# A change to a kernel

A Trainium2 kernel in Tile. Each change is traced through the code before it is run; then its result is given, and at the end why.

## The inputs

From the reference program:

~~~python
kernel_name = 'mk_cond_seq_d1_seqx_r2_a9e13e'
_drawn_inputs = setup_inputs
def setup_inputs(seed: int=0):
    np.random.seed(seed)
    _w = jnp.asarray
    def _rec_inputs():
        import jax
        import jax.numpy as jnp
        _rk = jax.random.key(seed)
        x = 7.22e-05 + 1 * jax.random.normal(jax.random.fold_in(_rk, 1), (2, 2048, 512), jnp.float32)
        _lenS = 2048 - jax.random.randint(jax.random.fold_in(_rk, 7), (2,), 0, max(1, 2048 // 4) + 1, jnp.int32)
        _lenS2 = 2048 - jax.random.randint(jax.random.fold_in(_rk, 8), (2,), 0, max(1, 2048 // 4) + 1, jnp.int32)
        cond_1024 = 0.0061147 + 1.02565 * jax.random.normal(jax.random.fold_in(_rk, 11), (2, 512), jnp.float32)
        return (x, cond_1024)
    x, cond_1024 = _rec_inputs()
    def _L0_cond_setup():
        import jax, jax.numpy as jnp
        import numpy as np
        DIM = 512
        FF_MULT = 2
        EPS = 1e-06
        def _ln(x):
            mu = jnp.mean(x, axis=-1, keepdims=True)
            var = jnp.mean(jnp.square(x - mu), axis=-1, keepdims=True)
            return (x - mu) * jax.lax.rsqrt(var + EPS)
        key = jax.random.key(seed)
        ks = jax.random.split(key, 12)
        b, n, d = (4, 1024, DIM)
        h = FF_MULT * d
        s = lambda fan_in: 1.0 / np.sqrt(fan_in)
        return {'x': jax.random.normal(ks[0], (b, n, d), jnp.float32), 't': jax.random.normal(ks[1], (b, d), jnp.float32), 'ada_w': jax.random.normal(ks[2], (d, 6 * d), jnp.float32) * s(d), 'ada_b': jnp.zeros((6 * d,), jnp.float32), 'ssm_w1': jax.random.normal(ks[3], (d, d), jnp.float32) * s(d), 'ssm_b1': jnp.zeros((d,), jnp.float32), 'ssm_w2': jax.random.normal(ks[4], (d, d), jnp.float32) * s(d), 'ssm_b2': jnp.zeros((d,), jnp.float32), 'ff_w1': jax.random.normal(ks[5], (d, h), jnp.float32) * s(d), 'ff_b1': jnp.zeros((h,), jnp.float32), 'ff_w2': jax.random.normal(ks[6], (h, d), jnp.float32) * s(h), 'ff_b2': jnp.zeros((d,), jnp.float32)}
    _L0_cond_all = _L0_cond_setup()
    _L0_cond_in = {k: v for k, v in _L0_cond_all.items() if k in ('ada_w', 'ada_b', 'ssm_w1', 'ssm_b1', 'ssm_w2', 'ssm_b2', 'ff_w1', 'ff_b1', 'ff_w2', 'ff_b2')}
    del _L0_cond_all
    return {'x': x, 'cond_1024': cond_1024, 'L0_cond_ada_w': _L0_cond_in['ada_w'], 'L0_cond_ada_b': _L0_cond_in['ada_b'], 'L0_cond_ssm_w1': _L0_cond_in['ssm_w1'], 'L0_cond_ssm_b1': _L0_cond_in['ssm_b1'], 'L0_cond_ssm_w2': _L0_cond_in['ssm_w2'], 'L0_cond_ssm_b2': _L0_cond_in['ssm_b2'], 'L0_cond_ff_w1': _L0_cond_in['ff_w1'], 'L0_cond_ff_b1': _L0_cond_in['ff_b1'], 'L0_cond_ff_w2': _L0_cond_in['ff_w2'], 'L0_cond_ff_b2': _L0_cond_in['ff_b2']}
def setup_inputs(seed=0):
    import zlib
    import numpy as np
    out = dict(_drawn_inputs(seed))
    spreads = {'L0_cond_ada_b': (0.0, 0.1),
     'L0_cond_ssm_b1': (0.0, 0.1),
     'L0_cond_ssm_b2': (0.0, 0.1),
     'L0_cond_ff_b1': (0.0, 0.1),
     'L0_cond_ff_b2': (0.0, 0.1)}
    factors = {}
    for name, (base, spread) in spreads.items():
        noise = np.random.default_rng([zlib.crc32(name.encode()), seed]).standard_normal(out[name].shape)
        drawn = base * np.exp(spread * noise) if base else spread * noise
        out[name] = jnp.asarray(drawn.astype(out[name].dtype))
    for name, factor in factors.items():
        out[name] = (out[name] * factor).astype(out[name].dtype)
    return out
~~~

## The kernel

This version passes the check below.

~~~python
from contextlib import ExitStack
import concourse.bass as bass
import concourse.tile as tile
from concourse import mybir
from concourse._compat import with_exitstack
from concourse.masks import make_identity
F32 = mybir.dt.float32
AF = mybir.ActivationFunctionType
ALU = mybir.AluOpType
EPS = 1e-06
@with_exitstack
def kernel_body(
    ctx: ExitStack,
    tc: tile.TileContext,
    x: bass.AP,
    cond: bass.AP,
    ada_w: bass.AP,
    ada_b: bass.AP,
    w1: bass.AP,
    b1: bass.AP,
    w2: bass.AP,
    b2: bass.AP,
    fw1: bass.AP,
    fb1: bass.AP,
    fw2: bass.AP,
    fb2: bass.AP,
    out: bass.AP,
):
    nc = tc.nc
    P = 128
    B, N, D = x.shape
    H = fw1.shape[1]
    KD = D // P
    KH = H // P
    C = 4
    TB = C * P
    NBLK = B * N // TB
    PER_B = N // TB
    NADA = ada_w.shape[1] // D
    const = ctx.enter_context(tc.tile_pool(name="const", bufs=1))
    adap = ctx.enter_context(tc.tile_pool(name="ada", bufs=4))
    xp = ctx.enter_context(tc.tile_pool(name="x", bufs=4))
    work = ctx.enter_context(tc.tile_pool(name="work", bufs=1))
    small = ctx.enter_context(tc.tile_pool(name="small", bufs=3))
    ps_t = ctx.enter_context(tc.tile_pool(name="ps_t", bufs=2, space=bass.MemoryType.PSUM))
    ps_h = ctx.enter_context(tc.tile_pool(name="ps_h", bufs=3, space=bass.MemoryType.PSUM))
    ps_o = ctx.enter_context(tc.tile_pool(name="ps_o", bufs=3, space=bass.MemoryType.PSUM))
    x_blk = x.flatten_outer_dims().rearrange("(i p c) d -> i p c d", p=P, c=C)
    out_blk = out.flatten_outer_dims().rearrange("(i p c) d -> i p c d", p=P, c=C)
    R_COND, R_ADA = 0, B * KD
    R_B1 = R_ADA + NADA * KD
    R_FB1 = R_B1 + KD
    ROWS = R_FB1 + KH
    rows = const.tile([ROWS, P], F32, tag="rows", name="rows")
    nc.sync.dma_start(out=rows[R_COND:R_ADA, :], in_=cond.rearrange("b (k p) -> (b k) p", p=P))
    nc.sync.dma_start(out=rows[R_ADA:R_B1, :], in_=ada_b.rearrange("(k p) -> k p", p=P))
    nc.sync.dma_start(out=rows[R_B1:R_FB1, :], in_=b1.rearrange("(k p) -> k p", p=P))
    nc.sync.dma_start(out=rows[R_FB1:ROWS, :], in_=fb1.rearrange("(k p) -> k p", p=P))
    xs = {}
    def load_x(i):
        xs[i] = xp.tile([P, C, D], F32, tag="x", name=f"x_{i}")
        nc.sync.dma_start(out=xs[i], in_=x_blk[i])
    ada = {}
    def load_ada(g):
        ada[g] = adap.tile([P, KD, D], F32, tag="ada", name=f"ada_{g}")
        nc.sync.dma_start(
            out=ada[g], in_=ada_w[:, g * D : (g + 1) * D].rearrange("(k p) n -> p k n", p=P)
        )
    def load_w(name, w):
        t = const.tile([P, w.shape[0] // P, w.shape[1]], F32, tag=name, name=name)
        nc.sync.dma_start(out=t, in_=w.rearrange("(k p) n -> p k n", p=P))
        return t
    def load_row(name, row):
        t = const.tile([P, D], F32, tag=name, name=name)
        nc.sync.dma_start(out=t, in_=row.unsqueeze(0).to_broadcast([P, D]))
        return t
    load_x(0)
    load_ada(0)
    load_ada(1)
    w1_sb = load_w("w1", w1)
    load_ada(2)
    gb_bc = {2: load_row("gb_msa", ada_b[2 * D : 3 * D])}
    w2_sb = load_w("w2", w2)
    b2_bc = load_row("b2_bc", b2)
    load_x(1)
    load_ada(3)
    fw1_sb = load_w("fw1", fw1)
    load_ada(4)
    load_ada(5)
    gb_bc[5] = load_row("gb_mlp", ada_b[5 * D : 6 * D])
    fw2_sb = load_w("fw2", fw2)
    fb2_bc = load_row("fb2_bc", fb2)
    load_x(2)
    ident = const.tile([P, P], F32, tag="ident", name="ident")
    make_identity(nc, ident)
    colsT = const.tile([P, ROWS], F32, tag="colsT", name="colsT")
    pt = ps_t.tile([P, 512], F32, tag="t", name="rowsT")
    nc.tensor.transpose(pt[:, :ROWS], rows, ident[:ROWS, :ROWS])
    nc.vector.tensor_copy(colsT, pt[:, :ROWS])
    b1T = colsT[:, R_B1:R_FB1]
    fb1T = colsT[:, R_FB1:ROWS]
    siluT = const.tile([P, KD, B], F32, tag="siluT", name="siluT")
    nc.scalar.activation(
        siluT.rearrange("p k b -> p b k"),
        colsT[:, R_COND:R_ADA].rearrange("p (b k) -> p b k", b=B),
        AF.Silu,
    )
    silu_bc = const.tile([P, KD * B, P], F32, tag="silu_bc", name="silu_bc")
    nc.vector.tensor_copy(
        silu_bc,
        siluT.rearrange("p k b -> p (k b)").unsqueeze(2).to_broadcast([P, KD * B, P]),
    )
    def modulation(g0):
        m = const.tile([P, 2 * KD, B], F32, tag=f"mod_{g0}", name=f"mod_{g0}")
        pm = ps_t.tile([P, 512], F32, tag="t", name=f"pmod_{g0}")
        pv = pm[:, : 2 * KD * B].rearrange("p (j b) -> p j b", b=B)
        for j in range(2 * KD):
            g, n = g0 + j // KD, j % KD
            for k in range(KD):
                nc.tensor.matmul(
                    pv[:, j, :],
                    ada[g][:, k, n * P : (n + 1) * P],
                    siluT[:, k, :],
                    start=(k == 0),
                    stop=(k == KD - 1),
                )
        bias = colsT[:, R_ADA + g0 * KD : R_ADA + (g0 + 2) * KD]
        nc.vector.tensor_tensor(
            m, pv, bias.unsqueeze(2).to_broadcast([P, 2 * KD, B]), ALU.add
        )
        nc.vector.tensor_scalar(m[:, KD:, :], m[:, KD:, :], 1.0, None, ALU.add)
        return m
    def gates(g):
        found = []
        for b in range(B):
            pg = ps_o.tile([P, D], F32, tag="o", name=f"pgate_{g}_{b}")
            for k in range(KD):
                nc.tensor.matmul(
                    pg, silu_bc[:, k * B + b, :], ada[g][:, k, :], start=(k == 0), stop=(k == KD - 1)
                )
            t = const.tile([P, D], F32, tag=f"gate_{g}_{b}", name=f"gate_{g}_{b}")
            nc.vector.tensor_tensor(t, pg, gb_bc[g], ALU.add)
            found.append(t)
        return found
    def norm(i, which):
        xt = xs[i]
        st = small.tile([P, C, nc.vector.BN_STATS_DIM], F32, tag="st", name=f"st{which}_{i}")
        mv = small.tile([P, C, nc.vector.BN_AGGR_DIM], F32, tag="mv", name=f"mv{which}_{i}")
        for c in range(C):
            nc.vector.bn_stats(st[:, c, :], xt[:, c, :])
            nc.vector.bn_aggr(mv[:, c, :], st[:, c, :])
        ve = small.tile([P, C], F32, tag="ve", name=f"ve{which}_{i}")
        nc.vector.tensor_scalar(ve, mv[:, :, 1], EPS, None, ALU.add)
        sd = small.tile([P, C], F32, tag="sd", name=f"sd{which}_{i}")
        nc.scalar.activation(sd, ve, AF.Sqrt)
        r = small.tile([P, C], F32, tag="r", name=f"r{which}_{i}")
        nc.vector.reciprocal(r, sd)
        e = small.tile([P, C], F32, tag="e", name=f"e{which}_{i}")
        nc.vector.tensor_tensor(e, r, r, ALU.mult)
        nc.vector.tensor_tensor(e, e, ve, ALU.mult)
        nc.vector.tensor_scalar(e, e, -0.5, 1.5, ALU.mult, ALU.add)
        rstd = small.tile([P, C], F32, tag="rstd", name=f"rstd{which}_{i}")
        nc.vector.tensor_tensor(rstd, r, e, ALU.mult)
        xn = work.tile([P, C, D], F32, tag="xn", name=f"xn{which}_{i}", bufs=2)
        for c in range(C):
            nc.vector.tensor_scalar(
                xn[:, c, :], xt[:, c, :], mv[:, c, 0:1], rstd[:, c : c + 1], ALU.subtract, ALU.mult
            )
        return xn
    def modulated(i, which, xn, mod):
        b = i // PER_B
        nT = work.tile([P, KD, TB], F32, tag=f"nT{which}", name=f"nT{which}_{i}")
        for k in range(KD):
            pt = ps_t.tile([P, TB], F32, tag="t", name=f"pt{which}_{i}_{k}")
            for c in range(C):
                nc.tensor.transpose(
                    pt[:, c * P : (c + 1) * P], xn[:, c, k * P : (k + 1) * P], ident
                )
            shift, scale = mod[:, k, b : b + 1], mod[:, KD + k, b : b + 1]
            if k % 2 == 0:
                nc.vector.tensor_scalar(nT[:, k, :], pt, scale, shift, ALU.mult, ALU.add)
            else:
                nc.scalar.activation(nT[:, k, :], pt, AF.Identity, bias=shift, scale=scale)
        return nT
    def hidden(i, which, nT, w, bT, func):
        K = w.shape[2] // P
        hT = work.tile([P, K, TB], F32, tag=f"hT{which}", name=f"hT{which}_{i}")
        for m in range(K):
            ph = ps_h.tile([P, TB], F32, tag="h", name=f"ph{which}_{i}_{m}")
            for k in range(KD):
                nc.tensor.matmul(
                    ph, w[:, k, m * P : (m + 1) * P], nT[:, k, :], start=(k == 0), stop=(k == KD - 1)
                )
            nc.scalar.activation(hT[:, m, :], ph, func, bias=bT[:, m : m + 1])
        return hT
    def residual(i, which, hT, w, b_bc, gate, slots, add):
        K = w.shape[1]
        for c in slots:
            po = ps_o.tile([P, D], F32, tag="o", name=f"po{which}_{i}_{c}")
            for k in range(K):
                nc.tensor.matmul(
                    po, hT[:, k, c * P : (c + 1) * P], w[:, k, :], start=(k == 0), stop=(k == K - 1)
                )
            t = work.tile([P, D], F32, tag="res", name=f"res{which}_{i}_{c}", bufs=3)
            nc.vector.tensor_tensor(t, po, b_bc, ALU.add)
            nc.gpsimd.tensor_tensor(t, t, gate[i // PER_B], ALU.mult)
            add.tensor_tensor(xs[i][:, c, :], xs[i][:, c, :], t, ALU.add)
    def store(i, half):
        s = slice(half * C // 2, (half + 1) * C // 2)
        nc.sync.dma_start(out=out_blk[i][:, s, :], in_=xs[i][:, s, :])
    mod_msa = modulation(0)
    n1 = modulated(0, 1, norm(0, 1), mod_msa)
    n2 = mod_mlp = gate_msa = gate_mlp = None
    for i in range(-1, NBLK):
        nxt, h1 = i + 1 < NBLK, None
        if i >= 0 and i + 3 < NBLK:
            load_x(i + 3)
        if nxt:
            h1 = hidden(i + 1, 1, n1, w1_sb, b1T, AF.Gelu)
        if gate_msa is None:
            gate_msa = gates(2)
        if i >= 0:
            h2 = hidden(i, 2, n2, fw1_sb, fb1T, AF.Gelu_apprx_tanh)
        if nxt:
            residual(i + 1, 1, h1, w2_sb, b2_bc, gate_msa, range(C), nc.vector)
            xn2 = norm(i + 1, 2)
        if i + 2 < NBLK:
            xn1 = norm(i + 2, 1)
        if mod_mlp is None:
            mod_mlp = modulation(3)
            gate_mlp = gates(5)
        if i >= 0:
            residual(i, 2, h2, fw2_sb, fb2_bc, gate_mlp, range(C // 2), nc.gpsimd)
            store(i, 0)
        if i + 2 < NBLK:
            n1 = modulated(i + 2, 1, xn1, mod_msa)
        if i >= 0:
            residual(i, 2, h2, fw2_sb, fb2_bc, gate_mlp, range(C // 2, C), nc.gpsimd)
            store(i, 1)
        if nxt:
            n2 = modulated(i + 1, 2, xn2, mod_mlp)
_INS = [
    "x",
    "cond_1024",
    "L0_cond_ada_w",
    "L0_cond_ada_b",
    "L0_cond_ssm_w1",
    "L0_cond_ssm_b1",
    "L0_cond_ssm_w2",
    "L0_cond_ssm_b2",
    "L0_cond_ff_w1",
    "L0_cond_ff_b1",
    "L0_cond_ff_w2",
    "L0_cond_ff_b2",
]
_OUTS = [((2, 2048, 512), "float32")]
def kernel(**inputs):
    import numpy as _np
    import concourse.bacc as _bacc
    import concourse.tile as _tile
    from concourse import mybir as _mybir
    from concourse.bass_utils import run_bass_kernel_spmd as _run
    nc = _bacc.Bacc("TRN2", target_bir_lowering=False, num_devices=1)
    arrays, args = {}, []
    for name in _INS:
        a = _np.ascontiguousarray(inputs[name])
        arrays[f"in_{name}_dram"] = a
        args.append(
            nc.dram_tensor(
                f"in_{name}_dram", a.shape, _mybir.dt.from_np(a.dtype), kind="ExternalInput"
            ).ap()
        )
    for i, (shape, dtype) in enumerate(_OUTS):
        dt = _mybir.dt.from_np(_np.dtype(dtype))
        args.append(nc.dram_tensor(f"out_{i}_dram", shape, dt, kind="ExternalOutput").ap())
    with _tile.TileContext(nc) as tc:
        kernel_body(tc, *args)
    r = _run(nc, [arrays], core_ids=[0])
    got = tuple(r.results[0][f"out_{i}_dram"] for i in range(len(_OUTS)))
    return got[0]
~~~

## The check

Each version is built for the chip and then run in the instruction-level simulator with its race detector on. The run must end, and the outputs must be finite and agree with the reference within bounds. A version can fail by a data race, a semaphore race, a deadlock, NaN or inf, wrong values, a read of memory that it has not written, or a refusal by the build. The simulator fills memory that was never written with NaN and refuses most reads of bytes that still belong to an earlier tile. Tile gives a tile its slot at its first write; tiles of one tag take their slots in the order in which the code first writes them, while other ready work may be reordered; a deadlock over slots is found when the kernel is built.

## Change 1, to the kernel above

~~~diff
--- before.py
+++ after.py
@@ -34,17 +34,18 @@
     KH = H // P
     C = 4
     TB = C * P
+    HT = TB // 2
     NBLK = B * N // TB
     PER_B = N // TB
     NADA = ada_w.shape[1] // D
     const = ctx.enter_context(tc.tile_pool(name="const", bufs=1))
-    adap = ctx.enter_context(tc.tile_pool(name="ada", bufs=4))
-    xp = ctx.enter_context(tc.tile_pool(name="x", bufs=4))
+    big = ctx.enter_context(tc.tile_pool(name="big", bufs=8))
+    sums = ctx.enter_context(tc.tile_pool(name="sums", bufs=5))
     work = ctx.enter_context(tc.tile_pool(name="work", bufs=1))
     small = ctx.enter_context(tc.tile_pool(name="small", bufs=3))
     ps_t = ctx.enter_context(tc.tile_pool(name="ps_t", bufs=2, space=bass.MemoryType.PSUM))
-    ps_h = ctx.enter_context(tc.tile_pool(name="ps_h", bufs=3, space=bass.MemoryType.PSUM))
-    ps_o = ctx.enter_context(tc.tile_pool(name="ps_o", bufs=3, space=bass.MemoryType.PSUM))
+    ps_g = ctx.enter_context(tc.tile_pool(name="ps_g", bufs=2, space=bass.MemoryType.PSUM))
+    ctx.enter_context(tc.manual_schedule(engines={mybir.EngineType.PE}))
     x_blk = x.flatten_outer_dims().rearrange("(i p c) d -> i p c d", p=P, c=C)
     out_blk = out.flatten_outer_dims().rearrange("(i p c) d -> i p c d", p=P, c=C)
     R_COND, R_ADA = 0, B * KD
@@ -56,22 +57,24 @@
     nc.sync.dma_start(out=rows[R_ADA:R_B1, :], in_=ada_b.rearrange("(k p) -> k p", p=P))
     nc.sync.dma_start(out=rows[R_B1:R_FB1, :], in_=b1.rearrange("(k p) -> k p", p=P))
     nc.sync.dma_start(out=rows[R_FB1:ROWS, :], in_=fb1.rearrange("(k p) -> k p", p=P))
+    def big_tile(name):
+        return big.tile([P, KD, D], F32, tag="big", name=name)
     xs = {}
     def load_x(i):
-        xs[i] = xp.tile([P, C, D], F32, tag="x", name=f"x_{i}")
+        xs[i] = big_tile(f"x_{i}")
         nc.sync.dma_start(out=xs[i], in_=x_blk[i])
     ada = {}
     def load_ada(g):
-        ada[g] = adap.tile([P, KD, D], F32, tag="ada", name=f"ada_{g}")
+        ada[g] = big_tile(f"ada_{g}")
         nc.sync.dma_start(
             out=ada[g], in_=ada_w[:, g * D : (g + 1) * D].rearrange("(k p) n -> p k n", p=P)
         )
-    def load_w(name, w):
-        t = const.tile([P, w.shape[0] // P, w.shape[1]], F32, tag=name, name=name)
+    def load_w(name, w, t=None):
+        if t is None:
+            t = const.tile([P, w.shape[0] // P, w.shape[1]], F32, tag=name, name=name)
         nc.sync.dma_start(out=t, in_=w.rearrange("(k p) n -> p k n", p=P))
         return t
-    def load_row(name, row):
-        t = const.tile([P, D], F32, tag=name, name=name)
+    def load_row(t, row):
         nc.sync.dma_start(out=t, in_=row.unsqueeze(0).to_broadcast([P, D]))
         return t
     load_x(0)
@@ -79,18 +82,18 @@
     load_ada(1)
     w1_sb = load_w("w1", w1)
     load_ada(2)
-    gb_bc = {2: load_row("gb_msa", ada_b[2 * D : 3 * D])}
+    brows = big_tile("brows")
+    gb_bc = {2: load_row(brows[:, 0, :], ada_b[2 * D : 3 * D])}
     w2_sb = load_w("w2", w2)
-    b2_bc = load_row("b2_bc", b2)
+    b2_bc = load_row(brows[:, 1, :], b2)
     load_x(1)
     load_ada(3)
     fw1_sb = load_w("fw1", fw1)
     load_ada(4)
     load_ada(5)
-    gb_bc[5] = load_row("gb_mlp", ada_b[5 * D : 6 * D])
+    gb_bc[5] = load_row(brows[:, 2, :], ada_b[5 * D : 6 * D])
     fw2_sb = load_w("fw2", fw2)
-    fb2_bc = load_row("fb2_bc", fb2)
-    load_x(2)
+    fb2_bc = load_row(brows[:, 3, :], fb2)
     ident = const.tile([P, P], F32, tag="ident", name="ident")
     make_identity(nc, ident)
     colsT = const.tile([P, ROWS], F32, tag="colsT", name="colsT")
@@ -105,7 +108,7 @@
         colsT[:, R_COND:R_ADA].rearrange("p (b k) -> p b k", b=B),
         AF.Silu,
     )
-    silu_bc = const.tile([P, KD * B, P], F32, tag="silu_bc", name="silu_bc")
+    silu_bc = sums.tile([P, KD * B, P], F32, tag="s", name="silu_bc")
     nc.vector.tensor_copy(
         silu_bc,
         siluT.rearrange("p k b -> p (k b)").unsqueeze(2).to_broadcast([P, KD * B, P]),
@@ -133,15 +136,81 @@
     def gates(g):
         found = []
         for b in range(B):
-            pg = ps_o.tile([P, D], F32, tag="o", name=f"pgate_{g}_{b}")
+            pg = ps_g.tile([P, D], F32, tag="x", name=f"pgate_{g}_{b}")
             for k in range(KD):
                 nc.tensor.matmul(
                     pg, silu_bc[:, k * B + b, :], ada[g][:, k, :], start=(k == 0), stop=(k == KD - 1)
                 )
-            t = const.tile([P, D], F32, tag=f"gate_{g}_{b}", name=f"gate_{g}_{b}")
+            t = work.tile([P, D], F32, tag="gate", name=f"gate_{g}_{b}", bufs=3)
             nc.vector.tensor_tensor(t, pg, gb_bc[g], ALU.add)
             found.append(t)
         return found
+    def quarters(lo, hi, a, b):
+        return {"11": lo[:, :, a], "12": hi[:, :, a], "21": lo[:, :, b], "22": hi[:, :, b]}
+    def sums_of_first(q, s, eng, eng2=None):
+        eng2 = eng2 or eng
+        eng.tensor_tensor(s[1], q["11"], q["21"], ALU.subtract)
+        eng.tensor_tensor(q["21"], q["21"], q["22"], ALU.add)
+        eng2.tensor_tensor(s[0], q["21"], q["11"], ALU.subtract)
+        eng2.tensor_tensor(s[2], q["12"], s[0], ALU.subtract)
+    def sums_of_second(q, s, eng, eng2=None):
+        eng2 = eng2 or eng
+        eng.tensor_tensor(s[1], q["22"], q["12"], ALU.subtract)
+        eng.tensor_tensor(q["12"], q["12"], q["11"], ALU.subtract)
+        eng2.tensor_tensor(s[0], q["22"], q["12"], ALU.subtract)
+        eng2.tensor_tensor(s[2], q["21"], s[0], ALU.subtract)
+    def first_operands(q, s):
+        return {"P1": q["11"], "P2": q["12"], "P3": s[2], "P4": q["22"], "P5": q["21"], "P6": s[0], "P7": s[1]}
+    def second_operands(q, s):
+        return {"P1": q["11"], "P2": q["21"], "P3": q["22"], "P4": s[2], "P5": q["12"], "P6": s[0], "P7": s[1]}
+    def weight_of_first(name, w_sb):
+        K, M = w_sb.shape[1], w_sb.shape[2]
+        s = const.tile([P, 3, K // 2, M // 2], F32, tag=f"{name}_s", name=f"{name}_s")
+        lo, hi = w_sb[:, : K // 2, :], w_sb[:, K // 2 :, :]
+        q = quarters(lo, hi, slice(0, M // 2), slice(M // 2, M))
+        s = [s[:, j] for j in range(3)]
+        sums_of_first(q, s, nc.vector)
+        return first_operands(q, s)
+    w2_s, fw2_s = [
+        const.tile([P, 3, w.shape[0] // P // 2, D // 2], F32, tag=f"{n}_s", name=f"{n}_s")
+        for n, w in (("w2", w2), ("fw2", fw2))
+    ]
+    def weight_of_second(w_sb, s, gate, eng):
+        K = w_sb.shape[1]
+        for k in range(K):
+            eng.tensor_tensor(w_sb[:, k, :], w_sb[:, k, :], gate, ALU.mult)
+        lo, hi = w_sb[:, : K // 2, :], w_sb[:, K // 2 :, :]
+        q = {
+            "11": lo[:, :, : D // 2],
+            "12": lo[:, :, D // 2 :],
+            "21": hi[:, :, : D // 2],
+            "22": hi[:, :, D // 2 :],
+        }
+        s = [s[:, j] for j in range(3)]
+        sums_of_second(q, s, eng)
+        return second_operands(q, s)
+    ORDER = ("P1", "P2", "P6", "P5", "P7", "P3", "P4")
+    BANK = {"P1": "y", "P6": "y", "P7": "y", "P4": "y", "P2": "x", "P5": "v", "P3": "v"}
+    def group(name, kdim, lhs, rhs, after):
+        ps = {}
+        for p in ORDER:
+            b = BANK[p]
+            fresh = b not in ps
+            if fresh:
+                ps[b] = ps_g.tile([P, 2, HT], F32, tag=b, name=f"p{b}_{name}")
+            for j in range(2):
+                for k in range(kdim):
+                    nc.tensor.matmul(
+                        ps[b][:, j, :],
+                        lhs(p, j, k),
+                        rhs(p, j, k),
+                        start=(fresh and j == 0 and k == 0),
+                        stop=(p in ("P2", "P3", "P4") and k == kdim - 1),
+                        skip_group_check=True,
+                    )
+            after(p, ps)
+    def tmp(name):
+        return work.tile([P, 2, HT], F32, tag="tmp", name=name, bufs=5)
     def norm(i, which):
         xt = xs[i]
         st = small.tile([P, C, nc.vector.BN_STATS_DIM], F32, tag="st", name=f"st{which}_{i}")
@@ -161,81 +230,182 @@
         nc.vector.tensor_scalar(e, e, -0.5, 1.5, ALU.mult, ALU.add)
         rstd = small.tile([P, C], F32, tag="rstd", name=f"rstd{which}_{i}")
         nc.vector.tensor_tensor(rstd, r, e, ALU.mult)
-        xn = work.tile([P, C, D], F32, tag="xn", name=f"xn{which}_{i}", bufs=2)
+        xn = []
         for c in range(C):
+            t = work.tile([P, D], F32, tag="xn", name=f"xn{which}_{i}_{c}", bufs=3)
             nc.vector.tensor_scalar(
-                xn[:, c, :], xt[:, c, :], mv[:, c, 0:1], rstd[:, c : c + 1], ALU.subtract, ALU.mult
+                t, xt[:, c, :], mv[:, c, 0:1], rstd[:, c : c + 1], ALU.subtract, ALU.mult
             )
+            xn.append(t)
         return xn
     def modulated(i, which, xn, mod):
         b = i // PER_B
-        nT = work.tile([P, KD, TB], F32, tag=f"nT{which}", name=f"nT{which}_{i}")
+        nT = big_tile(f"nT{which}_{i}")
         for k in range(KD):
             pt = ps_t.tile([P, TB], F32, tag="t", name=f"pt{which}_{i}_{k}")
             for c in range(C):
                 nc.tensor.transpose(
-                    pt[:, c * P : (c + 1) * P], xn[:, c, k * P : (k + 1) * P], ident
+                    pt[:, c * P : (c + 1) * P], xn[c][:, k * P : (k + 1) * P], ident
                 )
             shift, scale = mod[:, k, b : b + 1], mod[:, KD + k, b : b + 1]
             if k % 2 == 0:
                 nc.vector.tensor_scalar(nT[:, k, :], pt, scale, shift, ALU.mult, ALU.add)
             else:
                 nc.scalar.activation(nT[:, k, :], pt, AF.Identity, bias=shift, scale=scale)
-        return nT
-    def hidden(i, which, nT, w, bT, func):
-        K = w.shape[2] // P
-        hT = work.tile([P, K, TB], F32, tag=f"hT{which}", name=f"hT{which}_{i}")
-        for m in range(K):
-            ph = ps_h.tile([P, TB], F32, tag="h", name=f"ph{which}_{i}_{m}")
-            for k in range(KD):
-                nc.tensor.matmul(
-                    ph, w[:, k, m * P : (m + 1) * P], nT[:, k, :], start=(k == 0), stop=(k == KD - 1)
-                )
-            nc.scalar.activation(hT[:, m, :], ph, func, bias=bT[:, m : m + 1])
-        return hT
-    def residual(i, which, hT, w, b_bc, gate, slots, add):
-        K = w.shape[1]
-        for c in slots:
-            po = ps_o.tile([P, D], F32, tag="o", name=f"po{which}_{i}_{c}")
-            for k in range(K):
-                nc.tensor.matmul(
-                    po, hT[:, k, c * P : (c + 1) * P], w[:, k, :], start=(k == 0), stop=(k == K - 1)
-                )
-            t = work.tile([P, D], F32, tag="res", name=f"res{which}_{i}_{c}", bufs=3)
-            nc.vector.tensor_tensor(t, po, b_bc, ALU.add)
-            nc.gpsimd.tensor_tensor(t, t, gate[i // PER_B], ALU.mult)
-            add.tensor_tensor(xs[i][:, c, :], xs[i][:, c, :], t, ALU.add)
+        s = sums.tile([P, 3, KD // 2, HT], F32, tag="s", name=f"nS{which}_{i}")
+        s = [s[:, j] for j in range(3)]
+        lo, hi = nT[:, : KD // 2, :], nT[:, KD // 2 :, :]
+        q = {"11": lo[:, :, :HT], "12": lo[:, :, HT:], "21": hi[:, :, :HT], "22": hi[:, :, HT:]}
+        sums_of_second(q, s, nc.gpsimd)
+        return second_operands(q, s)
+    def hidden(i, which, rhs, wops, bT, func, lo, hi, g):
+        m0 = 2 * g
+        half = bT.shape[1] // 2
+        tmps = {}
+        name = f"h{which}_{i}_{g}"
+        def bias(r):
+            cols = bT[:, r * half + m0 : r * half + m0 + 2]
+            return cols.unsqueeze(2).to_broadcast([P, 2, HT])
+        def act(dst, r, src, col):
+            nc.scalar.activation(dst[:, m0 : m0 + 2, col * HT : (col + 1) * HT], src, func)
+        def after(p, ps):
+            if p == "P1":
+                tmps["s1"] = tmp(f"s1{name}")
+                nc.vector.tensor_tensor(tmps["s1"], ps["y"], bias(0), ALU.add)
+            elif p == "P2":
+                nc.vector.tensor_tensor(tmps["s1"], ps["x"], tmps["s1"], ALU.add)
+                act(lo, 0, tmps["s1"], 0)
+            elif p == "P6":
+                tmps["u2"] = tmp(f"u2{name}")
+                nc.vector.tensor_tensor(tmps["u2"], ps["y"], bias(0), ALU.add)
+            elif p == "P5":
+                tmps["s5"] = tmp(f"s5{name}")
+                nc.vector.tensor_tensor(tmps["s5"], ps["v"], bias(1), ALU.add)
+            elif p == "P7":
+                nc.vector.tensor_tensor(tmps["s5"], ps["y"], tmps["s5"], ALU.add)
+                act(hi, 1, tmps["s5"], 1)
+            elif p == "P3":
+                nc.vector.tensor_tensor(tmps["u2"], ps["v"], tmps["u2"], ALU.add)
+                act(lo, 0, tmps["u2"], 1)
+            else:
+                for j in range(2):
+                    nc.scalar.activation(
+                        hi[:, m0 + j, :HT], ps["y"][:, j, :], func, bias=bT[:, half + m0 + j : half + m0 + j + 1]
+                    )
+        group(
+            name,
+            KD // 2,
+            lambda p, j, k: wops[p][:, k, (m0 + j) * P : (m0 + j + 1) * P],
+            lambda p, j, k: rhs[p][:, k, :],
+            after,
+        )
+    def add_bias(i, gb):
+        for c in range(C):
+            nc.gpsimd.tensor_tensor(xs[i][:, c, :], xs[i][:, c, :], gb, ALU.add)
+    def residual(i, which, hops, wops, kdim):
+        xt = xs[i]
+        F = D // 2
+        q = {
+            "11": xt[:, 0:2, :F],
+            "12": xt[:, 0:2, F:],
+            "21": xt[:, 2:4, :F],
+            "22": xt[:, 2:4, F:],
+        }
+        name = f"o{which}_{i}"
+        add = lambda o, a, b: nc.vector.tensor_tensor(o, a, b, ALU.add)
+        def after(p, ps):
+            if p == "P1":
+                add(q["11"], ps["y"], q["11"])
+            elif p == "P2":
+                add(q["11"], ps["x"], q["11"])
+            elif p == "P6":
+                add(q["12"], ps["y"], q["12"])
+            elif p == "P5":
+                add(q["22"], ps["v"], q["22"])
+            elif p == "P7":
+                add(q["22"], ps["y"], q["22"])
+            elif p == "P3":
+                add(q["12"], ps["v"], q["12"])
+            else:
+                add(q["21"], ps["y"], q["21"])
+        group(
+            name,
+            kdim,
+            lambda p, j, k: hops(p, j, k),
+            lambda p, j, k: wops[p][:, k, :],
+            after,
+        )
     def store(i, half):
         s = slice(half * C // 2, (half + 1) * C // 2)
         nc.sync.dma_start(out=out_blk[i][:, s, :], in_=xs[i][:, s, :])
+    def first_ops(i):
+        hA = big_tile(f"hA_{i}")
+        lo, hi = hA[:, : KD // 2, :], hA[:, KD // 2 :, :]
+        hidden(i, 1, n1, w1_ops, b1T, AF.Gelu, lo, hi, 0)
+        s = sums.tile([P, 3, KD // 2, HT], F32, tag="s", name=f"hSA_{i}")
+        s = [s[:, j] for j in range(3)]
+        q = quarters(lo, hi, slice(0, HT), slice(HT, TB))
+        sums_of_first(q, s, nc.gpsimd)
+        ops = first_operands(q, s)
+        return lambda p, j, k: ops[p][:, k, j * P : (j + 1) * P]
+    def second_ops(i):
+        lo, hi = big_tile(f"hClo_{i}"), big_tile(f"hChi_{i}")
+        parts = []
+        for g in range(KH // 4):
+            hidden(i, 2, n2, fw1_ops, fb1T, AF.Gelu_apprx_tanh, lo, hi, g)
+            s = sums.tile([P, 3, 2, HT], F32, tag="s", name=f"hSC_{i}_{g}")
+            s = [s[:, j] for j in range(3)]
+            q = quarters(lo[:, 2 * g : 2 * g + 2, :], hi[:, 2 * g : 2 * g + 2, :], slice(0, HT), slice(HT, TB))
+            sums_of_first(q, s, nc.gpsimd)
+            parts.append(first_operands(q, s))
+        return lambda p, j, k: parts[k // 2][p][:, k % 2, j * P : (j + 1) * P]
+    def gate_bias(gate, row, name):
+        t = work.tile([P, D], F32, tag="gb", name=name, bufs=2)
+        if row.space == bass.MemoryType.DRAM:
+            row = load_row(t, row)
+        nc.gpsimd.tensor_tensor(t, gate, row, ALU.mult)
+        return t
+    w1_ops = weight_of_first("w1", w1_sb)
     mod_msa = modulation(0)
     n1 = modulated(0, 1, norm(0, 1), mod_msa)
     n2 = mod_mlp = gate_msa = gate_mlp = None
+    w2_ops = fw2_ops = fw1_ops = gb2 = gfb2 = None
     for i in range(-1, NBLK):
-        nxt, h1 = i + 1 < NBLK, None
-        if i >= 0 and i + 3 < NBLK:
-            load_x(i + 3)
+        nxt, h1, h2 = i + 1 < NBLK, None, None
         if nxt:
-            h1 = hidden(i + 1, 1, n1, w1_sb, b1T, AF.Gelu)
+            h1 = first_ops(i + 1)
+        if i >= 0:
+            h2 = second_ops(i)
         if gate_msa is None:
             gate_msa = gates(2)
-        if i >= 0:
-            h2 = hidden(i, 2, n2, fw1_sb, fb1T, AF.Gelu_apprx_tanh)
         if nxt:
-            residual(i + 1, 1, h1, w2_sb, b2_bc, gate_msa, range(C), nc.vector)
+            b = (i + 1) // PER_B
+            if (i + 1) % PER_B == 0:
+                if b:
+                    load_w("w2", w2, w2_sb)
+                w2_ops = weight_of_second(w2_sb, w2_s, gate_msa[b], nc.gpsimd)
+                gb2 = gate_bias(gate_msa[b], b2 if b else b2_bc, f"gb2_{b}")
+            add_bias(i + 1, gb2)
+            residual(i + 1, 1, h1, w2_ops, KD // 2)
             xn2 = norm(i + 1, 2)
         if i + 2 < NBLK:
-            xn1 = norm(i + 2, 1)
+            if i >= 0:
+                load_x(i + 2)
+            n1 = modulated(i + 2, 1, norm(i + 2, 1), mod_msa)
         if mod_mlp is None:
+            fw1_ops = weight_of_first("fw1", fw1_sb)
             mod_mlp = modulation(3)
             gate_mlp = gates(5)
         if i >= 0:
-            residual(i, 2, h2, fw2_sb, fb2_bc, gate_mlp, range(C // 2), nc.gpsimd)
+            b = i // PER_B
+            if i % PER_B == 0:
+                if b:
+                    load_w("fw2", fw2, fw2_sb)
+                fw2_ops = weight_of_second(fw2_sb, fw2_s, gate_mlp[b], nc.gpsimd)
+                gfb2 = gate_bias(gate_mlp[b], fb2 if b else fb2_bc, f"gfb2_{b}")
+            add_bias(i, gfb2)
+            residual(i, 2, h2, fw2_ops, KH // 2)
             store(i, 0)
-        if i + 2 < NBLK:
-            n1 = modulated(i + 2, 1, xn1, mod_msa)
-        if i >= 0:
-            residual(i, 2, h2, fw2_sb, fb2_bc, gate_mlp, range(C // 2, C), nc.gpsimd)
             store(i, 1)
         if nxt:
             n2 = modulated(i + 1, 2, xn2, mod_mlp)
~~~

### Trace

1. Hunks in order.
- Pools: `adap`, `xp`, `ps_h` and `ps_o` go; `big` (8), `sums` (5) and `ps_g` (2) come; `manual_schedule` covers PE.
- Loads: x, ada and a shared `brows` become `big` tiles; `load_x(2)` leaves the prologue.
- `silu_bc` moves to `sums`, tag "s".
- Gates: PSUM tag "x", SBUF tag "gate", bufs=3.
- New Strassen-like helpers: quarter sums, tiles `w2_s`/`fw2_s` for them, and `group` over banks y, x, v.
- `norm` returns a list of C tiles, tag "xn", bufs=3, in place of one [P, C, D] tile with bufs=2.
- `modulated` writes a `big` tile and reads `xn[c]`; `hidden` and `residual` are rewritten over `group`; tag "tmp" has 5 bufs, tag "gb" 2.
- Main loop: weights gated per batch, `load_x(i + 2)`, new order.

2. PSUM space. Each `ps_g` tile is [P, 2, 256] or [P, 512] F32, so 2 KiB, one bank. Tags x, y and v with 2 bufs make 6 banks; `ps_t` makes 2. The total is 8, exactly the 8 banks.

3. SBUF space, bytes per partition, since the sum is near the limit.
- const: four weights 8192 + 8192 + 16384 + 16384 = 49152; sums 6144 + 12288 + 6144 + 12288 = 36864; rows, ident, colsT, siluT and two mods about 512 + 512 + 192 + 32 + 64 + 64 = 1376. Together 87392.
- big: 8 × 8192 = 65536. sums: 5 × 6144 = 30720.
- work: gate 6144, tmp 10240, xn 6144, gb 4096, so 26624.
- small: about 288 × 3 = 864.
- Total 211136. The Trainium skill's SBUF page gives about 208 KiB usable, 212992. About 1.8 KiB is left, so the space refusal does not arise.

4. Does the quarter algebra hold? For the first operand s[1] = A11−A21, A21 becomes A21+A22, s[0] = A21+A22−A11 and s[2] = A12−s[0]. For the second, B12 becomes B12−B11, s[0] = B22−B12+B11 and s[2] = B21−s[0]. Bank y gathers P1, P6, P7, P4; x holds P2; v gathers P5 then P3. P1+P2 is C11; y after P6 plus v after P3 is C12; v after P5 plus y after P7 is C22; y after P4 is C21. The signs agree with `"P4": s[2]`, which is used with B21−s[0].

5. Accumulation flags: `start=(fresh and j == 0 and k == 0)` fires once per bank. The PSUM page says this clears the bits of the whole 2 KiB bank, so the j=1 half overwrites first and adds later. P6 then adds onto P1 in y, as wanted.

6. `big` slots in the prologue. First writes: x_0, ada_0, ada_1, ada_2, brows, x_1, ada_3, ada_4 fill 8. ada_5 needs ada_0 or ada_1, both freed by `modulation(0)`, which depends on loads ahead of it on the sync queue and on colsT and siluT. nT1_0 takes the other. hA_0 then needs nT1_0, freed by the hidden group, or ada_2, freed by `gates(2)`, later on PE than the hidden group. Can PE get that far? Apart from their operands, the group's seven products wait only for VectorE reads into s1, u2 and s5 (3 of 5 tmp slots); the blocked writes of hA_0 are ScalarE activations. PE reaches `gates(2)`, which needs the second "x" bank and then the first, freed after P2's addition. By then nT1_0 is released and hA_0 gets its slot.

7. Gate slots: gate_2_0, gate_2_1 and gate_5_0 fill 3; gate_5_1 needs gate_2_0, last read by `weight_of_second` and `gate_bias` at i=-1, ahead of `gates(5)`. This one closes.

8. `xn` slots. The writer is
`t = work.tile([P, D], F32, tag="xn", name=f"xn{which}_{i}_{c}", bufs=3)`
inside `for c in range(C)` with C = 4. So one `norm` call first-writes four tiles into three slots. First call, `norm(0, 1)`: xn1_0_0, xn1_0_1 and xn1_0_2 take the slots; xn1_0_3 has to wait until one of the three is released.

9. When is one released? The readers are in `modulated`:
`for k in range(KD):` outside, `for c in range(C):` inside, with `nc.tensor.transpose(pt[:, c * P : (c + 1) * P], xn[c][:, k * P : (k + 1) * P], ident)`.
Each tile is read for k = 0, 1, 2 and 3. The last reads of xn1_0_0, xn1_0_1 and xn1_0_2 are all in k = 3. In PE order k = 0 runs c = 0, 1, 2, then c = 3, which reads xn1_0_3. PE is held to code order by `ctx.enter_context(tc.manual_schedule(engines={mybir.EngineType.PE}))`, so the k = 3 reads stand behind the k = 0, c = 3 transpose.
The circle is: xn1_0_3's write waits for a slot; the slot waits for a k = 3 transpose; that stands behind the k = 0, c = 3 transpose; that waits for xn1_0_3's write.

10. Could a different order open it? Suppose PE were free. The `pt` tiles have tag "t" in `ps_t` with 2 bufs. k = 0 and k = 1 take both banks, and each is evacuated whole by `tensor_scalar` or `activation` over `pt`, which needs the c = 3 block. k = 2 then has no bank, so no xn tile finishes its reads. The cycle closes without the manual order too. Could another xn tile lend its slot? This is the first use of the tag and no earlier tile exists. The old [P, C, D] tile held all four blocks in one slot and had no such wait.

11. Remaining places, briefly. GpSimd operands in the sums, `add_bias` and `gate_bias` are SBUF, so the PSUM ban is kept; each VectorE addition on a product takes one PSUM input. The reload of w2 and fw2 at b = 1 has tracked tile readers ahead of it. `load_x(2)` precedes `norm(2, 1)`. The body of `manual_schedule` is left out; the finding does not need it.

12. Weighing. The xn cycle arises at the first `norm`/`modulated` pair, ahead of any hidden product, and on every schedule: four live tiles, three slots. The space sum fits, so no refusal for room comes before it. The forecast is that the build finds a deadlock over the "xn" slots.

Verdict before the run: it deadlocks (chance of passing: 3 in 100).

### Result

The version deadlocked.

~~~text
DeadlockException: Deadlock detected!
Tile xn1_0_3_196 (needed by I-197, InstTensorScalarPtr from kernel.py::236) is waiting for a slot of tag 'xn' of pool 'work' (bufs=3); all of that tag's slots are held by xn1_0_0_190, xn1_0_1_192, xn1_0_2_194.
If the tiles on a line above must be live at the same time, raise bufs= for their tag or give some of them another tag.
  line 446, in kernel: with _tile.TileContext(nc) as tc:
~~~

## Trying a fix

Steps 8 and 9 found this: xn1_0_3 waits while xn1_0_0 to xn1_0_2 hold all bufs=3. Four slots are needed. `xn2 = norm(i + 1, 2)` repeats the slip: its four tiles would stay held across `norm(i + 2, 1)`, so it moves beside its reader.

~~~diff
--- before.py
+++ after.py
@@ -211,5 +211,5 @@
             after(p, ps)
     def tmp(name):
-        return work.tile([P, 2, HT], F32, tag="tmp", name=name, bufs=5)
+        return work.tile([P, 2, HT], F32, tag="tmp", name=name, bufs=4)
     def norm(i, which):
         xt = xs[i]
@@ -233,5 +233,5 @@
         xn = []
         for c in range(C):
-            t = work.tile([P, D], F32, tag="xn", name=f"xn{which}_{i}_{c}", bufs=3)
+            t = work.tile([P, D], F32, tag="xn", name=f"xn{which}_{i}_{c}", bufs=4)
             nc.vector.tensor_scalar(
                 t, xt[:, c, :], mv[:, c, 0:1], rstd[:, c : c + 1], ALU.subtract, ALU.mult
@@ -388,5 +388,4 @@
             add_bias(i + 1, gb2)
             residual(i + 1, 1, h1, w2_ops, KD // 2)
-            xn2 = norm(i + 1, 2)
         if i + 2 < NBLK:
             if i >= 0:
@@ -409,5 +408,5 @@
             store(i, 1)
         if nxt:
-            n2 = modulated(i + 1, 2, xn2, mod_mlp)
+            n2 = modulated(i + 1, 2, norm(i + 1, 2), mod_mlp)
 _INS = [
     "x",
~~~

Each norm's four tiles now fit and are read before the next norm needs them; `residual(i, 2, ...)` leaves xs[i + 1] unchanged. The fourth xn slot adds 2048 bytes, and `tmp` at four gives 2048 back, so the total stays 211136. One hidden group needs only three tmp tiles, and gates(2) follows the first group. The big and sums counts close; an uncounted hidden fault remains the risk. Chance of passing: 85 in 100.

The patched version passed the check.

The build now orders every instruction and the run passes in the simulator; the patched version was not run on a chip. The patch cures the fault. It gives up normalising block i + 1 ahead of `modulated(i + 2, 1, ...)` and `residual(i, 2, ...)`, and one `tmp` slot. The hunks were run only together: neither the need for the move nor the need to shrink `tmp` is proven alone.

## Why change 1 failed

Tiles of one tag that are live together need as many slots; the rule comes from the code and from the message's own advice. Before the change one [P, C, D] tile held all four blocks, and `bufs=2` left room for the `xn1` and the `xn2` set at once. Four slots hold one set, so each tile of the next set is written only after the last read of a tile of this one. The stop comes while the build orders instructions, so no program exists to reach a chip.

The trace in hindsight. The forecast was right. Steps 8 and 9 decided it. The sum 211136 recounts correctly, and about 1,700 bytes remain; a fourth xn slot alone needs 2048.

Step 10 stops at the first cycle; it leaves out that `xn2` stays live across the next `modulated`, which would block four slots too (not run alone). The message lists only "xn" and does not settle step 6, but the patched version keeps the `big` tiles and their loads as they were and passes, so its closing of those slots is borne out. The body of `manual_schedule` is left out, but step 10 reaches the cycle without it.

To carry over. When one tile is split into several of one tag, count how many are live between the first write and the last read, including sets kept across another call, and compare with `bufs`. Recheck the space sum before counting on one more slot.
